# A change to a kernel

A Trainium2 kernel in Tile. Each change is traced through the code before it is run; then its result is given, and at the end why.

## The reference

~~~python
import numpy as np
import jax
import jax.numpy as jnp
def _softmax(x, axis=-1):
    return jax.nn.softmax(x, axis=axis)
def _gelu(x):
    return jax.nn.gelu(x, approximate=True)
def _silu(x):
    return jax.nn.silu(x)
def _sigmoid(x):
    return jax.nn.sigmoid(x)
def _layernorm(x, axis=-1, eps=1e-5):
    m = jnp.mean(x, axis=axis, keepdims=True)
    v = jnp.var(x, axis=axis, keepdims=True)
    return (x - m) / jnp.sqrt(v + eps)
def _scatter_add(tgt, idx, src, axis=0):
    return tgt.at[idx].add(src)
def _segment_sum(src, seg, n):
    return jax.ops.segment_sum(src, seg, n)
kernel_name = 'mk_conv_preact_d2_conv_nchw256_f5fdcb'
def setup_inputs(seed: int = 0):
    np.random.seed(seed)
    _w = jnp.asarray
    def _rec_inputs():
        import jax
        import jax.numpy as jnp
        _gk = jax.random.key(seed)
        x = -0.0002023 + 1 * jax.random.normal(jax.random.fold_in(_gk, 1), (8, 256, 56, 56), jnp.float32)
        return x
    x = _rec_inputs()
    def _L0_conv_setup():
        import jax, jax.numpy as jnp
        import numpy as np
        K = 7
        PAD = 3
        G = 16
        key = jax.random.key(seed)
        ks = jax.random.split(key, 5)
        B, C, H, W = (8, 256, 56, 56)
        Cr = C // 4
        return {'x': jax.random.normal(ks[0], (B, C, H, W), dtype=jnp.float32), 'w_reduce': jax.random.normal(ks[1], (Cr, C), dtype=jnp.float32) * 0.05, 'b_reduce': jax.random.normal(ks[2], (Cr,), dtype=jnp.float32) * 0.05, 'w_span': jax.random.normal(ks[3], (K * K * G, Cr), dtype=jnp.float32) * 0.05, 'b_span': jax.random.normal(ks[4], (K * K * G,), dtype=jnp.float32) * 0.05}
    _L0_conv_all = _L0_conv_setup()
    _L0_conv_in = {k: v for k, v in _L0_conv_all.items() if k in ('w_reduce', 'b_reduce', 'w_span', 'b_span', )}
    del _L0_conv_all
    def _L1_conv_setup():
        import jax, jax.numpy as jnp
        import numpy as np
        from jax import lax
        BN_EPS = 1e-05
        def ternary_quantize(x):
            mx, mn = (jnp.max(x), jnp.min(x))
            lo = mn + (mx - mn) / 3
            hi = mx - (mx - mn) / 3
            return jnp.where(x < lo, -1.0, jnp.where(x > hi, 1.0, 0.0)).astype(x.dtype)
        def noised_tri_conv(x, w):
            tw = w - jnp.mean(w)
            tq = ternary_quantize(tw)
            out = lax.conv_general_dilated(x, tq, window_strides=(1, 1), padding=((1, 1), (1, 1)), dimension_numbers=('NCHW', 'OIHW', 'NCHW'))
            center = tq[:, :, 1, 1]
            extra = lax.stop_gradient(jnp.einsum('bchw,oc->bohw', x, center))
            return out + extra
        def batch_norm_train(x, gamma, beta):
            mean = jnp.mean(x, axis=(0, 2, 3), keepdims=True)
            var = jnp.var(x, axis=(0, 2, 3), keepdims=True)
            xhat = (x - mean) * lax.rsqrt(var + BN_EPS)
            return xhat * gamma[None, :, None, None] + beta[None, :, None, None]
        key = jax.random.key(seed)
        k = jax.random.split(key, 7)
        C = 256
        x = jax.random.normal(k[0], (16, C, 56, 56), dtype=jnp.float32)
        w1 = jax.random.normal(k[1], (C, C, 3, 3), dtype=jnp.float32) * 0.05
        w2 = jax.random.normal(k[2], (C, C, 3, 3), dtype=jnp.float32) * 0.05
        g1 = jax.random.uniform(k[3], (C,), dtype=jnp.float32, minval=0.5, maxval=1.5)
        b1 = jax.random.normal(k[4], (C,), dtype=jnp.float32) * 0.1
        g2 = jax.random.uniform(k[5], (C,), dtype=jnp.float32, minval=0.5, maxval=1.5)
        b2 = jax.random.normal(k[6], (C,), dtype=jnp.float32) * 0.1
        return {'x': x, 'w1': w1, 'w2': w2, 'g1': g1, 'b1': b1, 'g2': g2, 'b2': b2}
    _L1_conv_all = _L1_conv_setup()
    _L1_conv_in = {k: v for k, v in _L1_conv_all.items() if k in ('w1', 'w2', 'g1', 'b1', 'g2', 'b2', )}
    del _L1_conv_all
    return {
        "x": x,
        "L0_conv_w_reduce": _L0_conv_in["w_reduce"],
        "L0_conv_b_reduce": _L0_conv_in["b_reduce"],
        "L0_conv_w_span": _L0_conv_in["w_span"],
        "L0_conv_b_span": _L0_conv_in["b_span"],
        "L1_conv_w1": _L1_conv_in["w1"],
        "L1_conv_w2": _L1_conv_in["w2"],
        "L1_conv_g1": _L1_conv_in["g1"],
        "L1_conv_b1": _L1_conv_in["b1"],
        "L1_conv_g2": _L1_conv_in["g2"],
        "L1_conv_b2": _L1_conv_in["b2"],
    }
def reference(x, L0_conv_w_reduce, L0_conv_b_reduce, L0_conv_w_span, L0_conv_b_span, L1_conv_w1, L1_conv_w2, L1_conv_g1, L1_conv_b1, L1_conv_g2, L1_conv_b2):
    import jax
    import jax.numpy as jnp
    def _L0_conv_ref(x, w_reduce, b_reduce, w_span, b_span):
        import jax, jax.numpy as jnp
        import numpy as np
        K = 7
        PAD = 3
        G = 16
        B, C, H, W = x.shape
        ker = jnp.einsum('bchw,oc->bohw', x, w_reduce) + b_reduce[None, :, None, None]
        ker = jnp.einsum('bchw,oc->bohw', ker, w_span) + b_span[None, :, None, None]
        ker = ker.reshape(B, G, 1, K * K, H, W)
        xp = jnp.pad(x, ((0, 0), (0, 0), (PAD, PAD), (PAD, PAD)))
        patches = jnp.stack([xp[:, :, i:i + H, j:j + W] for i in range(K) for j in range(K)], axis=2)
        patches = patches.reshape(B, G, C // G, K * K, H, W)
        out = (ker * patches).sum(axis=3)
        return out.reshape(B, C, H, W)
    def _L1_conv_ref(x, w1, w2, g1, b1, g2, b2):
        import jax, jax.numpy as jnp
        import numpy as np
        from jax import lax
        BN_EPS = 1e-05
        def ternary_quantize(x):
            mx, mn = (jnp.max(x), jnp.min(x))
            lo = mn + (mx - mn) / 3
            hi = mx - (mx - mn) / 3
            return jnp.where(x < lo, -1.0, jnp.where(x > hi, 1.0, 0.0)).astype(x.dtype)
        def noised_tri_conv(x, w):
            tw = w - jnp.mean(w)
            tq = ternary_quantize(tw)
            out = lax.conv_general_dilated(x, tq, window_strides=(1, 1), padding=((1, 1), (1, 1)), dimension_numbers=('NCHW', 'OIHW', 'NCHW'))
            center = tq[:, :, 1, 1]
            extra = lax.stop_gradient(jnp.einsum('bchw,oc->bohw', x, center))
            return out + extra
        def batch_norm_train(x, gamma, beta):
            mean = jnp.mean(x, axis=(0, 2, 3), keepdims=True)
            var = jnp.var(x, axis=(0, 2, 3), keepdims=True)
            xhat = (x - mean) * lax.rsqrt(var + BN_EPS)
            return xhat * gamma[None, :, None, None] + beta[None, :, None, None]
        out1 = noised_tri_conv(x, w1)
        out1 = batch_norm_train(out1, g1, b1)
        out1 = jax.nn.relu(out1)
        out2 = noised_tri_conv(out1, w2)
        out2 = batch_norm_train(out2, g2, b2)
        return jax.nn.relu(out1 + out2)
    def _gn(v, G=32, eps=1e-5):
        B_, C_, H_, W_ = v.shape
        g = v.reshape(B_, G, C_ // G, H_, W_)
        m = jnp.mean(g, axis=(2, 3, 4), keepdims=True)
        s = jnp.var(g, axis=(2, 3, 4), keepdims=True)
        return ((g - m) / jnp.sqrt(s + eps)).reshape(v.shape)
    def _ln_c(v, eps=1e-6):
        m = jnp.mean(v, axis=1, keepdims=True)
        s = jnp.var(v, axis=1, keepdims=True)
        return (v - m) / jnp.sqrt(s + eps)
    def _ln_t(v, eps=1e-5):
        m = jnp.mean(v, axis=-1, keepdims=True)
        s = jnp.var(v, axis=-1, keepdims=True)
        return (v - m) / jnp.sqrt(s + eps)
    def _to_tokens(v):
        B_, C_, H_, W_ = v.shape
        return v.reshape(B_, C_, H_ * W_).transpose(0, 2, 1)
    def _from_tokens(t, like):
        B_, C_, H_, W_ = like.shape
        return t.transpose(0, 2, 1).reshape(B_, C_, H_, W_)
    x = x + _L0_conv_ref(_gn(x), L0_conv_w_reduce, L0_conv_b_reduce, L0_conv_w_span, L0_conv_b_span)
    x = x + _L1_conv_ref(_gn(x), L1_conv_w1, L1_conv_w2, L1_conv_g1, L1_conv_b1, L1_conv_g2, L1_conv_b2)
    return x
~~~

## The kernel

This version passes the check below. Parts that the changes do not touch are left out, as marked.

~~~python
from contextlib import ExitStack
import concourse.bass as bass
import concourse.tile as tile
from concourse import mybir, bass_isa
from concourse._compat import with_exitstack
F32 = mybir.dt.float32
F32R = mybir.dt.float32r
AF = mybir.ActivationFunctionType
ALU = mybir.AluOpType
AX = mybir.AxisListType
PSUM = bass.MemoryType.PSUM
DRAM = bass.MemoryType.DRAM
P = 128
B, C, H, W = 8, 256, 56, 56
HW = H * W
CT = C // P
K, PAD, G = 7, 3, 16
KK = K * K
CR = C // 4
GN_EPS = 1e-5
BN_EPS = 1e-5
CH = P // 2
NCQ = C // CH
GQ = G // NCQ
GP = GQ // 2
HH = H // 2
NHW = HH * W
PY, PX = 3, 8
TY, TX = 10, W // PX
NP = PY * PX
NT = 2 * (TY - 1) * TX
NE = 2 * TX
QY, QX = PY + K - 1, PX + K - 1
NQ = QY * QX
LEAD = (PY - 1) * QX + PX - 1
WL = LEAD + NQ
NK = 4
NX = TX - NK
HQ = TY * PY + K - 1
RP = NK * P
SR = HH // 4
NSP = SR * QX
UNITS = ((0, 3, 0), (3, 3, 0), (6, 2, 0), (8, 4, 2), (12, 4, 1), (16, 4, 2), (20, 4, 1))
NU = GP * len(UNITS)
PER_ROW = (2, 1, 2, 1, 2, 1, 2, 1, 2, 0)
NQB = 4
QLEAD = 2
NCB = 4
NC = NHW // NCB
WT = 6
HT = H // 4 // 2
HR = 4 * HT
NH = HR * W
NM = HT * W
RAW = HR + 1
WP = W + 2
SCALE = 6.0
ORDER = (1, 2, 3, 4, 0, 5)
# ... lines 59 to 62 left out
):
    nc = tc.nc
    out = out.rearrange("b c h w -> b c (h w)")
    const = ctx.enter_context(tc.tile_pool(name="const", bufs=1))
    small = ctx.enter_context(tc.tile_pool(name="small", bufs=2))
    dram = ctx.enter_context(tc.tile_pool(name="dram", bufs=1, space=DRAM))
    def scratch(name):
        return [[dram.tile([P, HW], F32, tag=f"{name}_{b}_{t}", name=f"{name}_{b}_{t}")
                 for t in range(CT)] for b in range(B)]
    x1_d, y1_d, y2_d = scratch("x1d"), scratch("y1d"), scratch("y2d")
    wq_d = [dram.tile([P, WT * CT * 3 * C], F32, tag=f"wqd{i}", name=f"wqd{i}") for i in range(2)]
    xt_d = [[dram.tile([HQ * QX, RP], F32, tag=f"xtd{i}_{c}", name=f"xtd{i}_{c}")
             for c in range(NCQ)] for i in range(2)]
    def const_tile(shape, name):
        return const.tile(shape, F32, tag=name, name=name)
    def loaded(shape, name, src):
        t_ = const_tile(shape, name)
        nc.scalar.dma_start(t_, src)
        return t_
    grp_sb = loaded([P, P], "grp_sb", grp)
    g1_sb, b1_sb, g2_sb, b2_sb = (
# ... lines 84 to 86 left out
    nc1, nc2 = (const_tile([P, CT], name) for name in ("nc1", "nc2"))
    mv2 = const_tile([P, B, NCQ, 2], "mv2")
    gn2h = const_tile([P, B, NCQ, 2], "gn2h")
    gn2 = const_tile([P, B, CT, 2], "gn2")
    def rstd_of(var, eps, name):
        n = var.shape[1]
        ve = small.tile([P, n], F32, tag=f"rs_ve{n}", name=f"ve_{name}")
        nc.vector.tensor_scalar(ve, var, eps, None, ALU.add)
        sq = small.tile([P, n], F32, tag=f"rs_sq{n}", name=f"sq_{name}")
        nc.scalar.activation(sq, ve, AF.Sqrt)
        r0 = small.tile([P, n], F32, tag=f"rs_r0{n}", name=f"r0_{name}")
        nc.vector.reciprocal(r0, sq)
        e = small.tile([P, n], F32, tag=f"rs_e{n}", name=f"e_{name}")
# ... lines 100 to 102 left out
        r = small.tile([P, n], F32, tag=f"rs_r{n}", name=f"r_{name}")
        nc.vector.tensor_tensor(r, r0, e, ALU.mult)
        return r
    def image_stats(st, xt, j):
        nc.vector.bn_stats(st[:, j, :], xt[:, j * NC:(j + 1) * NC])
    def group_norm_params(mv, dst, psum_tile, name):
        n = mv.shape[1]
        ps = psum_tile(f"gnp_{name}")
        nc.tensor.matmul(ps[:, :2 * n], grp_sb, mv.rearrange("p n s -> p (n s)"),
                         start=True, stop=True)
        yield
        gm = small.tile([P, n, 2], F32, tag=f"gn_gm{n}", name=f"gm_{name}")
        nc.vector.tensor_copy(gm.rearrange("p n s -> p (n s)"), ps[:, :2 * n])
        d = small.tile([P, n], F32, tag=f"gn_d{n}", name=f"d_{name}")
        nc.vector.tensor_tensor(d, mv[:, :, 0], gm[:, :, 0], ALU.subtract)
        nc.vector.tensor_tensor(d, d, d, ALU.mult)
        ps2 = psum_tile(f"gnp2_{name}")
        nc.tensor.matmul(ps2[:, :n], grp_sb, d, start=True, stop=True)
        yield
        var = small.tile([P, n], F32, tag=f"gn_var{n}", name=f"var_{name}")
        nc.vector.tensor_tensor(var, ps2[:, :n], gm[:, :, 1], ALU.add)
        rs = rstd_of(var, GN_EPS, name)
        nc.vector.tensor_copy(dst[:, :, 0], rs)
        nc.vector.scalar_tensor_tensor(dst[:, :, 1], gm[:, :, 0], -1.0, rs, ALU.mult, ALU.mult)
    def batch_norm_params(stats, shift, gamma, beta, name):
        mv = small.tile([P, CT, 2], F32, tag="bn_mv", name=f"bmv_{name}")
        nc.vector.tensor_reduce(mv, stats, AX.X, ALU.add)
        nc.vector.tensor_scalar(mv, mv, 1.0 / (B * HW), None, ALU.mult)
        d = small.tile([P, CT], F32, tag="bn_d", name=f"bd_{name}")
        nc.vector.tensor_tensor(d, mv[:, :, 0], mv[:, :, 0], ALU.mult)
# ... lines 133 to 139 left out
        nc.vector.tensor_tensor(bi, beta, bi, ALU.subtract)
        return sc, bi
    def quantize(dst, w_dram, qp, psum_tile, name):
        nf = CT * 9 * C
        def col(n):
            return qp.tile([P, 1], F32, tag=n, name=f"{n}_{name}")
        ones = qp.tile([P, P], F32, tag="ones", name=f"ones_{name}")
        nc.vector.memset(ones, 1.0)
        w = qp.tile([P, 3, CT, 3, C], F32, tag="w", name=f"w_{name}")
        u = qp.tile([P, WT, CT, 3, C], F32, tag="u", name=f"u_{name}")
        g1 = qp.tile([P, CT, 3, C], F32, tag="g1", name=f"g1_{name}")
# ... lines 151 to 157 left out
        nc.vector.tensor_reduce(mn, flat, AX.X, ALU.min)
        nc.vector.tensor_scalar(mn, mn, -1.0, None, ALU.mult)
        amx, amn = col("amx"), col("amn")
        nc.gpsimd.partition_all_reduce(amx, mx, P, bass_isa.ReduceOp.max)
        nc.gpsimd.partition_all_reduce(amn, mn, P, bass_isa.ReduceOp.max)
        ps = psum_tile(f"sum_{name}")
# ... lines 164 to 176 left out
        nc.vector.tensor_tensor(hi, amx, th, ALU.subtract)
        def row(v):
            return v.rearrange("p t k o -> p (t k o)")
        g = [row(u[:, 0]), row(g1), row(u[:, WT - 1])]
# ... lines 181 to 194 left out
    def conv_phase(stack, i, src_d, norm, stats, shift, dst_d):
        wqp = stack.enter_context(tc.tile_pool(name=f"wq{i}p", bufs=1))
        wq = wqp.tile([P, WT, CT, 3, C], F32R, tag="wq", name=f"wq_{i}")
        nc.sync.dma_start(wq.rearrange("p w t k o -> p (w t k o)").bitcast(F32), wq_d[i - 1])
        pad = stack.enter_context(tc.tile_pool(name=f"pad{i}", bufs=1))
        planes = stack.enter_context(tc.tile_pool(name=f"planes{i}", bufs=8))
        wk = stack.enter_context(tc.tile_pool(name=f"wk{i}", bufs=1))
        ps_c = stack.enter_context(tc.tile_pool(name=f"ps_c{i}", bufs=4, space=PSUM))
        xp = pad.tile([P, 4, CT, HT + 1, WP], F32, tag="xp", name=f"xp_{i}")
        nc.gpsimd.memset(xp, 0.0)
        def load(n):
            b, h = n // 2, n % 2
            raws = []
            for t in range(CT):
                raw = wk.tile([P, RAW * W], F32, tag=f"raw{t}", name=f"raw{i}_{n}_{t}")
                r0 = h * (H - RAW)
                nc.sync.dma_start(raw, src_d[b][t][:, r0 * W:(r0 + RAW) * W])
                raws.append(raw)
            return raws
        def temp(name, tag, bufs):
            return wk.tile([P, CT, HT * WP], F32, tag=tag, bufs=bufs, name=name)
        def transform(n, raws, out):
# ... lines 217 to 226 left out
            def d(k):
                return xp[:, k % 4, :, k // 4:k // 4 + HT, :].rearrange("p t r w -> p t (r w)")
            def lin(dst, x, c, y):
                nc.vector.scalar_tensor_tensor(dst, x, c, y, ALU.mult, ALU.add)
            def keep(k, r):
                hi, lo = (planes.tile([P, CT, HT * WP], F32R, tag=f"pl{j}",
                                      name=f"pl{i}_{n}_{k}_{j}") for j in range(2))
                nc.scalar.copy(hi, r)
                nc.vector.tensor_tensor(lo, r, hi.bitcast(F32), ALU.subtract)
                out[k] = [v.rearrange("p t (r w) -> p t r w", w=WP) for v in (hi, lo)]
            def tmp(name):
                return temp(f"{name}{i}_{n}", "ta", 4)
            def res(k):
                return temp(f"r{k}{i}_{n}", "tr", 4)
# ... lines 241 to 274 left out
        def statistics(n, y):
            if n == 0:
                mv = small.tile([P, CT, 2], F32, tag="sh_mv", name=f"sh_mv{i}")
                for to in range(CT):
                    st = small.tile([P, 6], F32, tag=f"sh_st{to}", name=f"sh_st{i}_{to}")
# ... lines 280 to 282 left out
            for to in range(CT):
                for j, f in enumerate((AF.Identity, AF.Square)):
                    dummy = wk.tile([P, NH], F32, tag="dummy", name=f"dummy{i}_{n}_{to}_{j}")
# ... lines 286 to 291 left out
        for _ in transform(0, raws, nxt):
            pass
        raws = load(1)
        for n in range(2 * B):
# ... lines 296 to 302 left out
            y = wk.tile([P, CT, NH], F32, tag="y", bufs=2, name=f"y{i}_{n}")
            yr = [y.rearrange("p o (r k w) -> p o k r w", k=4, w=W)[:, :, k] for k in range(4)]
            def row_of(k, x, c, z, op):
                for to in range(CT):
                    nc.vector.scalar_tensor_tensor(yr[k][:, to], x[:, to], c, z[:, to],
                                                   ALU.mult, op)
            def half(name):
                return wk.tile([P, CT, HT, W], F32, tag=name, name=f"{name}{i}_{n}")
            m = {}
            for k in ORDER:
                ps = ps_c.tile([P, CT, 512], F32, tag="conv", name=f"c{i}_{n}_{k}")
                for to in range(CT):
                    c, last = 0, CT * 3 * 2 - 1
                    for t in range(CT):
                        for dx in range(3):
                            for part in cur[k]:
                                nc.tensor.matmul(
                                    ps[:, to, :NM], wq[:, k, t, dx, to * P:(to + 1) * P],
                                    part[:, t, :, dx:dx + W], start=(c == 0), stop=(c == last))
                                c += 1
                m[k] = ps[:, :, :NM].rearrange("p o (r w) -> p o r w", w=W)
                next(done, None)
                if k in (2, 4):
                    e = half("e")
                    nc.scalar.copy(e, m[k])
                if k == 2:
                    s, d = half("s"), half("d")
                    nc.vector.tensor_tensor(s, m[1], e, ALU.add)
                    nc.vector.tensor_tensor(d, m[1], e, ALU.subtract)
                elif k == 4:
                    s2, d2 = half("s2"), half("d2")
                    nc.vector.tensor_tensor(s2, m[3], e, ALU.add)
# ... lines 335 to 337 left out
                    for z, z2, c in ((s, s2, 0.5), (d, d2, 4.0)):
                        flat, flat2 = (v.rearrange("p o r w -> p (o r w)") for v in (z, z2))
                        nc.vector.scalar_tensor_tensor(flat, flat2, c, flat,
                                                       ALU.mult, ALU.subtract)
                elif k == 0:
                    row_of(0, m[0], 1.5, s, ALU.add)
                elif k == 5:
                    row_of(3, m[5], 6.0, d, ALU.add)
                next(steps, None)
            for _ in steps:
                pass
# ... lines 349 to 351 left out
        for _ in done:
            pass
    with ExitStack() as ph1:
        ps_p = ph1.enter_context(tc.tile_pool(name="ps_p", bufs=2, space=PSUM))
        ps_a = ph1.enter_context(tc.tile_pool(name="ps_a", bufs=2, space=PSUM))
        def ps_tile(name):
            return ps_p.tile([P, 2, 512], F32, tag="ps", name=name)
        def ps_flat(name):
            return ps_tile(name).rearrange("p a f -> p (a f)")
        xpool = ph1.enter_context(tc.tile_pool(name="xpool", bufs=2 * NCQ - 1))
        fix = ph1.enter_context(tc.tile_pool(name="fix", bufs=1))
        work = ph1.enter_context(tc.tile_pool(name="work", bufs=2))
        def load_x(b, c, j):
            if j == 0:
                xs[b, c] = xpool.tile([P, NHW], F32, tag="x", name=f"x_{b}_{c}")
            part = slice(j * NHW // 2, (j + 1) * NHW // 2)
            nc.sync.dma_start(xs[b, c][:, part], x[b, c, :, part])
        def gn1_stats(b, c, j):
            if j == 0:
                gst1[c] = small.tile([P, NCB, 6], F32, tag="gn_st", name=f"st_{b}_{c}")
                if c == 0:
                    mvs[b] = small.tile([P, NCQ, 2], F32, tag="gn_mv", name=f"mv_{b}")
            image_stats(gst1[c], xs[b, c], j)
            if j == NCB - 1:
                nc.vector.bn_aggr(mvs[b][:, c, :], gst1[c].rearrange("p n s -> p (n s)"))
        def params(b):
            dst = small.tile([P, NCQ, 2], F32, tag="gn1", name=f"gn1_{b}")
            yield from group_norm_params(mvs.pop(b), dst, ps_flat, f"a{b}")
            ps = ps_flat(f"br_{b}")
            for c in range(NCQ):
                nc.vector.tensor_scalar(
                    wrn[:, c, :].rearrange("p (i r) -> p i r", i=2),
                    wr[:, c, :].unsqueeze(1).to_broadcast([P, 2, CR]),
                    dst[:, c, 0:1], None, ALU.mult)
                for i in range(2):
                    nc.tensor.matmul(ps[i * CR:(i + 1) * CR, :1], wr[:CH, c, :], dst[:CH, c, 1:2],
                                     start=(c == 0), stop=(c == NCQ - 1))
            edge = small.tile([P, 2, NCQ], F32, tag="gn1e", name=f"gn1e_{b}")
            for j in range(2):
                nc.vector.tensor_scalar(edge[:, j], dst[:, :, 1], side_sb[:, j:j + 1], None, ALU.mult)
            prm[b], prm_edge[b] = dst, edge
            yield
            nc.vector.tensor_tensor(brn, br, ps[:, :1], ALU.add)
        gst1, mvs = {}, {}
        prm, prm_edge, xs = {}, {}, {}
        for c in range(NCQ):
            for j in range(2):
                load_x(0, c, j)
        def fixed(shape, name, src=None):
            t_ = fix.tile(shape, F32, tag=name, name=name)
            if src is not None:
                nc.scalar.dma_start(t_, src)
            return t_
        ident_sb = fixed([P, P], "ident_sb", ident)
        half_sb = fixed([P, 2], "half_sb", half)
        wr, wrn = fixed([P, NCQ, CR], "wr"), fixed([P, NCQ, 2 * CR], "wrn")
        br, brn = fixed([P, 1], "br"), fixed([P, 1], "brn")
        for j in range(2):
            nc.scalar.dma_start(br[j * CR:(j + 1) * CR, :], b_red)
            nc.scalar.dma_start(wr[j * CH:(j + 1) * CH], w_red.rearrange("(t p) o -> p t o", p=CH))
        wl = fixed([P, NCQ, GP, WL], "wl", w_line)
        bt = fixed([NQ, NCQ, GQ, NP], "bt", b_tile)
        kr = [fixed([P, PX, NT + (NE if py == 0 else 0)], f"kr{py}") for py in range(PY)]
        side_sb = fixed([P, 2], "side_sb", side)
        xn = fixed([P, NK, SR, QX], "xn")
        nc.gpsimd.memset(xn, 0.0)
        xe = [fixed([P, NX, HQ, QX], f"xe{i}") for i in range(2)]
# ... lines 419 to 421 left out
        for d in (d for ds in xt_d for d in ds):
            for r0, n in ((0, PAD), (PAD + HH, HQ - PAD - HH)):
                e = n * QX * RP // P
                nc.sync.dma_start(
                    bass.AP(d[:].tensor, d[:].offset + r0 * QX * RP, [[e, P], [1, e]]), zero[:, :e])
        def reduce(b, py):
            n = len(range(py, HH, PY))
            for i0 in range(0, n, TY // 2):
                m = min(TY // 2, n - i0)
                ps = ps_tile(f"pk_{b}_{py}_{i0}")
                r0 = i0 * PY + py
                for c in range(NCQ):
                    for h in range(2):
                        rows = slice(h * CH, (h + 1) * CH)
                        src = xs[b, c].rearrange("p (r w) -> p r w", w=W)
                        nc.tensor.matmul(ps[:, h, :m * W], wrn[rows, c, :],
                                         src[rows, r0:r0 + (m - 1) * PY + 1:PY, :],
                                         start=(c == 0), stop=(c == NCQ - 1))
                src = ps[:, :, :m * W].rearrange("p h (k x) -> p h x k", x=PX)
                whole = min(m, TY - 1 - i0)
                nc.scalar.activation(
                    kr[py][:, :, :NT].rearrange("p x (h k) -> p h x k", h=2)
                    [:, :, :, i0 * TX:(i0 + whole) * TX],
                    src[:, :, :, :whole * TX], AF.Identity, bias=brn)
                if whole < m:
                    nc.scalar.activation(
                        kr[py][:, :, NT:].rearrange("p x (h k) -> p h x k", h=2),
                        src[:, :, :, whole * TX:], AF.Identity, bias=brn)
        PLACES = ((PAD, 0, PX, 0), (0, PX - PAD, PAD, -1), (PAD + PX, 0, PAD, 1))
        def spread(dst, src, k0, nk, scale, bias):
            v = src.rearrange("p (r k j) -> p k r j", k=TX, j=PX)
            for x0, j0, n, d in PLACES:
                i, f = max(k0 + d, 0), min(k0 + d + nk, TX)
                nc.gpsimd.tensor_scalar(
                    dst[:, i - d - k0:f - d - k0, :, x0:x0 + n], v[:, i:f, :, j0:j0 + n],
                    scale, bias, ALU.mult, ALU.add)
        def surround(b, c):
            dst, p = xe[c % 2], prm[b]
            around = work.tile([P, 2, PAD * W], F32, tag="xa", name=f"xa_{b}_{c}")
            nc.sync.dma_start(around.rearrange("p s f -> p (s f)"), x_around[b, c])
            for part in (0, 1, None, 2, 3):
                if part is None:
                    for j, r0 in enumerate((0, PAD + HH)):
                        spread(dst[:, :, r0:r0 + PAD], around[:, j], NK, NX,
                               p[:, c, 0:1], prm_edge[b][:, j, c:c + 1])
                else:
                    r0 = part * SR
                    spread(dst[:, :, PAD + r0:PAD + r0 + SR], xs[b, c][:, r0 * W:(r0 + SR) * W],
                           NK, NX, p[:, c, 0:1], p[:, c, 1:2])
                yield
        def prep(b):
            for c in range(NCQ):
                d = xt_d[b % 2][c][:]
                def store(src, row, o=None, d=d):
                    n = src.shape[0]
                    if o is None:
                        src, to = src.rearrange("p k c -> p (k c)"), [[1, RP]]
                    else:
                        to = [[P, NK], [1, CH]]
                    nc.sync.dma_start(
                        bass.AP(d.tensor, d.offset + row * QX * RP + (o or 0), [[RP, n]] + to), src)
                for s in range(HH // SR):
                    spread(xn, xs[b, c][:, s * SR * W:(s + 1) * SR * W], 0, NK,
                           prm[b][:, c, 0:1], prm[b][:, c, 1:2])
                    yield
                    pt = ps_a.tile([P, 512], F32, tag="pt", name=f"pt_{b}_{c}_{s}")
                    for k in range(NK):
                        nc.tensor.transpose(pt[:NSP, k * P:(k + 1) * P],
                                            xn[:, k].rearrange("p r x -> p (r x)"), ident_sb)
                    stg = work.tile([P, NK, P], F32, tag="stg", name=f"stg_{b}_{c}_{s}")
                    nc.scalar.copy(stg[:NSP].rearrange("p k c -> p (k c)"), pt[:NSP, :RP])
                    tasks.append(lambda stg=stg, s=s: store(stg[:NSP], PAD + s * SR))
                    e = PAD * QX
                    if s == 0:
                        tasks.append(lambda stg=stg: store(stg[:e, :, CH:], PAD + HH, 0))
                    elif s == HH // SR - 1:
                        tasks.append(lambda stg=stg: store(stg[NSP - e:NSP, :, :CH], 0, CH))
                    yield
        tasks = []
        def transfer(n=1):
            while tasks and n:
                tasks.pop(0)()
                n -= 1
        def load_q(b, c, ty):
            q = qpool.tile([P, TX, P], F32, tag="q", name=f"q_{b}_{c}_{ty}")
            d = xt_d[b % 2][c][:]
            src = bass.AP(d.tensor, d.offset + PY * ty * QX * RP, [[RP, NQ], [1, RP]])
            nc.sync.dma_start(q[:NQ, :NK].rearrange("p k c -> p (k c)"), src)
            return q
        def transpose_q(b, c, ty):
            pt = ps_a.tile([P, 512], F32, tag="pt", name=f"ptq_{b}_{c}_{ty}")
            for k in range(NX):
                nc.tensor.transpose(
                    pt[:NQ, k * P:(k + 1) * P],
                    xe[c % 2][:, k, PY * ty:PY * ty + QY].rearrange("p r x -> p (r x)"), ident_sb)
            nc.scalar.copy(loads[b, c, ty][:NQ, NK:].rearrange("p k c -> p (k c)"),
                           pt[:NQ, :NX * P])
        def views(a):
            n = NT * GQ * NP
            return (a[:NQ, :n].rearrange("q (t f) -> q t f", t=NT),
                    a[:NQ, n:].rearrange("q (t f) -> q t f", t=NE))
        def generate(b, c, a):
            whole, rest = (v.rearrange("q t (g p) -> q g p t", g=GQ) for v in views(a))
            for u in range(NU):
                gp, (p0, n, na) = u // len(UNITS), UNITS[u % len(UNITS)]
                ps = ps_tile(f"pg_{b}_{c}_{u}")
                nt = NT + (NE if p0 < PX else 0)
                nv, g0 = n - na, 2 * gp
                order = list(range(nv, n)) + list(range(nv))
                for j in order:
                    py, px = (p0 + j) // PX, (p0 + j) % PX
                    o = LEAD - py * QX - px
                    for i in range(2):
                        rows = slice(i * CR, (i + 1) * CR)
                        if j < nv:
                            dst = ps[:NQ, i, j:nv * nt:nv]
                        else:
                            dst = ps[:NQ, i, j * nt:(j + 1) * nt]
                        nc.tensor.matmul(dst, wl[rows, c, gp, o:o + NQ], kr[py][rows, px, :],
                                         start=True, stop=True)
                for j in range(nv, n):
                    for i in range(2):
                        nc.scalar.activation(
                            whole[:, g0 + i, p0 + j], ps[:NQ, i, j * nt:(j + 1) * nt],
                            AF.Identity, bias=bt[:, c, g0 + i, p0 + j:p0 + j + 1])
                for dst, t0, t1 in ((whole, 0, NT), (rest, NT, nt)):
                    if t0 < t1:
                        nc.vector.tensor_tensor(
                            dst[:, g0:g0 + 2, p0:p0 + nv].rearrange("q g p t -> q g t p"),
                            ps[:NQ, :, t0 * nv:t1 * nv].rearrange("q i (t p) -> q i t p", p=nv),
                            bt[:, c, g0:g0 + 2, p0:p0 + nv].unsqueeze(2).to_broadcast(
                                [NQ, 2, t1 - t0, nv]),
                            ALU.add)
                if c == NCQ - 1 and b + 1 < B and gp == GP - 1 and p0 + n in (PX, 2 * PX, NP):
                    reduce(b + 1, (p0 + n) // PX - 1)
                yield
        def apply_row(b, c, a, ty):
            ps = ps_a.tile([P, 512], F32, tag="pa", name=f"pa_{b}_{c}_{ty}")
            q = loads.pop((b, c, ty))
            whole, rest = views(a)
            if ty < TY - 1:
                av, n, t0, t1 = whole, NP, ty * TX, (TY - 1 + ty) * TX
            else:
                av, n, t0, t1 = rest, PX, 0, TX
            for k in range(TX):
                for h, t in enumerate((t0, t1)):
                    for g in range(GP):
                        o = h * CH + g * 32
                        nc.tensor.matmul(ps[o:o + 32, k * 2 * n:(k + 1) * 2 * n],
                                         q[:NQ, k, o:o + 32],
                                         av[:, t + k, g * 2 * n:(g + 1) * 2 * n],
                                         start=True, stop=True)
            return ps, n
        def pick_out(b, c, ty, ps, n):
            even, odd = (ps[:, :TX * 2 * n].rearrange("c (k h p) -> c k h p", k=TX, h=2)
                         [:, :, h] for h in range(2))
            inv = work.tile([P, TX, NP], F32, tag="inv", bufs=3, name=f"inv_{b}_{c}_{ty}")
            iv = inv[:, :, :n]
            nc.scalar.activation(iv, even, AF.Copy, scale=half_sb[:, 0:1])
            nc.vector.scalar_tensor_tensor(iv, odd, half_sb[:, 1:2], iv, ALU.mult, ALU.add)
            y, m = ty * PY, n // PX
            xv = xs[b, c][:, y * W:(y + m) * W].rearrange("p (y t x) -> p y t x", t=TX, x=PX)
            nc.gpsimd.tensor_tensor(
                xv, xv, iv.rearrange("p t (y x) -> p y t x", x=PX), ALU.add)
        queue = [(b, c, ty) for b in range(B) for c in range(NCQ) for ty in range(TY)]
        loads = {}
        def prefetch():
            if queue:
                k = queue.pop(0)
                loads[k] = load_q(*k)
        def store_x1(b, c, h):
            nc.sync.dma_start(
                x1_d[b][c // 2][c % 2 * CH:(c % 2 + 1) * CH, h * NHW:(h + 1) * NHW],
                xs[b, c][h * CH:(h + 1) * CH])
        gst = {}
        def gn2_stats(b, c, ty):
            if ty == 1:
                gst[b, c] = (small.tile([P, NCB, 6], F32, tag="gn_st2", name=f"st2_{b}_{c}"), 0)
            st, j = gst[b, c]
            while j < NCB and ((j + 1) * NC <= ty * PY * W or ty == TY):
                image_stats(st, xs[b, c], j)
                j += 1
            gst[b, c] = (st, j)
            if ty == TY:
                nc.vector.bn_aggr(mv2[:, b, c, :], st.rearrange("p n s -> p (n s)"))
        newest = {}
        def pin(start=False):
            here = nc.cur_bb.bb.instructions
            fresh = []
            for i in reversed(here):
                if newest.get("all") is i:
                    break
                fresh.append(i)
            newest["all"] = here[-1]
            for i in reversed(fresh):
                if i.engine in newest and not start:
                    tc.add_manual_dep(
                        i, newest[i.engine].name,
                        mybir.DependencyInfo(mybir.DependencyClass.NoSync,
                                             mybir.DependencyReason.DATA),
                        reason="order of the text")
                newest[i.engine] = i
        for c in range(NCQ):
            for j in range(NCB):
                gn1_stats(0, c, j)
        for _ in params(0):
            pass
        for py in range(PY):
            reduce(0, py)
        for _ in prep(0):
            transfer(len(tasks))
        apool = ph1.enter_context(tc.tile_pool(name="apool", bufs=1))
        def matrices(m):
            return (apool if m % 2 == 0 else apool1).tile(
                [P, (NT * NP + NE * PX) * GQ], F32, tag=f"a{m % 2}", name=f"a_{m}")
        a_next = matrices(0)
        with tc.tile_pool(name="qp", bufs=1) as qp:
            quantize(wq_d[0], w1, qp, ps_flat, "w1")
            for _ in generate(0, 0, a_next):
                pass
            quantize(wq_d[1], w2, qp, ps_flat, "w2")
        apool1 = ph1.enter_context(tc.tile_pool(name="apool1", bufs=1))
        qpool = ph1.enter_context(tc.tile_pool(name="qpool", bufs=NQB))
        quarters = [(b, c) for b in range(B) for c in range(NCQ)]
        X_AT = (0, 1, 4, 5, 7, 8, 14, 15)
        STRIPS_AT = 23
        for _ in range(NQB):
            prefetch()
        for _ in surround(0, 0):
            pass
        rows = [(b, c, ty) for b, c in quarters for ty in range(TY)]
        for k in rows[:QLEAD]:
            transpose_q(*k)
        pin(start=True)
        last = None
        strips = iter(())
        for m, (b, c) in enumerate(quarters):
            a = a_next
            gen = iter(())
            if m + 1 < len(quarters):
                a_next = matrices(m + 1)
                gen = generate(*quarters[m + 1], a_next)
                around = surround(*quarters[m + 1])
            more = b + 1 < B
            for ty in range(TY):
                r = c * TY + ty
                if last is not None and ty in (2, 3):
                    store_x1(*last, ty - 2)
                elif more and r in X_AT:
                    load_x(b + 1, X_AT.index(r) // 2, X_AT.index(r) % 2)
                transfer(2)
                row = apply_row(b, c, a, ty)
                prefetch()
                if m * TY + ty + QLEAD < len(rows):
                    transpose_q(*rows[m * TY + ty + QLEAD])
                if more and r >= 20:
                    if r == 20:
                        norm = params(b + 1)
                    next(norm, None)
                if ty == 1 and last is not None:
                    gn2_stats(*last, TY)
                elif ty >= 2:
                    gn2_stats(b, c, ty - 1)
                if more and 4 <= r < 20:
                    gn1_stats(b + 1, (r - 4) // NCB, (r - 4) % NCB)
                pick_out(b, c, ty, *row)
                for _ in range(PER_ROW[ty]):
                    next(gen, None)
                if more and r == STRIPS_AT:
                    strips = prep(b + 1)
                next(strips, None)
                if ty % 2 == 0 and m + 1 < len(quarters):
                    next(around)
                pin()
            for _ in gen:
                pass
            last = b, c
        gn2_stats(*last, TY)
        for h in range(2):
            store_x1(*last, h)
        for _ in group_norm_params(mv2.rearrange("p b t s -> p (b t) s"),
                                   gn2h.rearrange("p b t s -> p (b t) s"), ps_flat, "gn2"):
            pass
        for h in range(2):
            rows = slice(h * CH, (h + 1) * CH)
            nc.vector.tensor_copy(gn2[rows], gn2h[rows, :, h::2, :])
    with ExitStack() as ph2:
        def norm_x1(dst, src, b, t):
            nc.scalar.activation(dst, src, AF.Identity,
                                 bias=gn2[:, b, t, 1:2], scale=gn2[:, b, t, 0:1])
        conv_phase(ph2, 1, x1_d, norm_x1, st1, nc1, y1_d)
    sc1, bi1 = batch_norm_params(st1, nc1, g1_sb, b1_sb, "bn1")
    with ExitStack() as ph3:
        def norm_y1(dst, src, b, t):
            nc.scalar.activation(dst, src, AF.Relu, bias=bi1[:, t:t + 1], scale=sc1[:, t:t + 1])
        conv_phase(ph3, 2, y1_d, norm_y1, st2, nc2, y2_d)
    sc2, bi2 = batch_norm_params(st2, nc2, g2_sb, b2_sb, "bn2")
    with tc.tile_pool(name="fin", bufs=2) as fin:
        for b in range(B):
            for t in range(CT):
                y1 = fin.tile([P, HW], F32, tag="y1", name=f"y1f_{b}_{t}")
                nc.sync.dma_start(y1, y1_d[b][t])
                y2 = fin.tile([P, HW], F32, tag="y2", name=f"y2f_{b}_{t}")
                nc.sync.dma_start(y2, y2_d[b][t])
                x1 = fin.tile([P, HW], F32, tag="x1", bufs=3, name=f"x1f_{b}_{t}")
# ... lines 727 to 732 left out
def kernel(x, L0_conv_w_reduce, L0_conv_b_reduce, L0_conv_w_span, L0_conv_b_span,
# ... lines 734 to 737 left out
    def per_channel(v):
        return np.ascontiguousarray(np.asarray(v).reshape(CT, P).T)
    def conv_weight(w):
        return np.ascontiguousarray(np.asarray(w).reshape(C, C, 9).transpose(1, 2, 0))
    def by_quarter(v):
        return np.ascontiguousarray(v.reshape(B, NCQ, CH, 2, -1).transpose(0, 1, 3, 2, 4)
                                    .reshape(B, NCQ, P, -1))
    xh = np.asarray(x)
    around = np.zeros((B, C, 2, 2, PAD, W), np.float32)
# ... lines 747 to 759 left out
    ins = {
# ... lines 761 to 772 left out
        "grp": np.tile(np.kron(np.eye(CH // 8), np.full((8, 8), 1.0 / 16.0)),
# ... lines 774 to 780 left out
    for name, a in ins.items():
        arrays[f"in_{name}"] = a
        args.append(nc.dram_tensor(f"in_{name}", a.shape, mybir.dt.from_np(a.dtype),
                                   kind="ExternalInput").ap())
    args.append(nc.dram_tensor("out_y", (B, C, H, W), F32, kind="ExternalOutput").ap())
# ... lines 786 to 790 left out
~~~

## The check

Each version is built for the chip and then run in the instruction-level simulator with its race detector on. The run must end, and the outputs must be finite and agree with the reference within bounds. A version can fail by a data race, a semaphore race, a deadlock, NaN or inf, wrong values, a read of memory that it has not written, or a refusal by the build. The simulator fills memory that was never written with NaN and refuses most reads of bytes that still belong to an earlier tile. Tile gives a tile its slot at its first write; tiles of one tag take their slots in the order in which the code first writes them, while other ready work may be reordered; a deadlock over slots is found when the kernel is built.

## Change 1, to the kernel above

~~~diff
--- before.py
+++ after.py
@@ -42,9 +42,9 @@
 NSP = SR * QX
 UNITS = ((0, 3, 0), (3, 3, 0), (6, 2, 0), (8, 4, 2), (12, 4, 1), (16, 4, 2), (20, 4, 1))
 NU = GP * len(UNITS)
-PER_ROW = (2, 1, 2, 1, 2, 1, 2, 1, 2, 0)
+PER_STEP = (3, 3, 3, 3, 2)
+NS = len(PER_STEP)
 NQB = 4
-QLEAD = 2
 NCB = 4
 NC = NHW // NCB
 WT = 6
@@ -116,6 +116,7 @@
         d = small.tile([P, n], F32, tag=f"gn_d{n}", name=f"d_{name}")
         nc.vector.tensor_tensor(d, mv[:, :, 0], gm[:, :, 0], ALU.subtract)
         nc.vector.tensor_tensor(d, d, d, ALU.mult)
+        yield
         ps2 = psum_tile(f"gnp2_{name}")
         nc.tensor.matmul(ps2[:, :n], grp_sb, d, start=True, stop=True)
         yield
@@ -356,6 +357,8 @@
         ps_a = ph1.enter_context(tc.tile_pool(name="ps_a", bufs=2, space=PSUM))
         def ps_tile(name):
             return ps_p.tile([P, 2, 512], F32, tag="ps", name=name)
+        def ps_one(name):
+            return ps_a.tile([P, 512], F32, tag="pt", name=name)
         def ps_flat(name):
             return ps_tile(name).rearrange("p a f -> p (a f)")
         xpool = ph1.enter_context(tc.tile_pool(name="xpool", bufs=2 * NCQ - 1))
@@ -376,20 +379,22 @@
                 nc.vector.bn_aggr(mvs[b][:, c, :], gst1[c].rearrange("p n s -> p (n s)"))
         def params(b):
             dst = small.tile([P, NCQ, 2], F32, tag="gn1", name=f"gn1_{b}")
-            yield from group_norm_params(mvs.pop(b), dst, ps_flat, f"a{b}")
-            ps = ps_flat(f"br_{b}")
+            yield from group_norm_params(mvs.pop(b), dst, ps_one, f"a{b}")
             for c in range(NCQ):
                 nc.vector.tensor_scalar(
                     wrn[:, c, :].rearrange("p (i r) -> p i r", i=2),
                     wr[:, c, :].unsqueeze(1).to_broadcast([P, 2, CR]),
                     dst[:, c, 0:1], None, ALU.mult)
-                for i in range(2):
-                    nc.tensor.matmul(ps[i * CR:(i + 1) * CR, :1], wr[:CH, c, :], dst[:CH, c, 1:2],
-                                     start=(c == 0), stop=(c == NCQ - 1))
             edge = small.tile([P, 2, NCQ], F32, tag="gn1e", name=f"gn1e_{b}")
             for j in range(2):
                 nc.vector.tensor_scalar(edge[:, j], dst[:, :, 1], side_sb[:, j:j + 1], None, ALU.mult)
             prm[b], prm_edge[b] = dst, edge
+            yield
+            ps = ps_one(f"br_{b}")
+            for c in range(NCQ):
+                for i in range(2):
+                    nc.tensor.matmul(ps[i * CR:(i + 1) * CR, :1], wr[:CH, c, :], dst[:CH, c, 1:2],
+                                     start=(c == 0), stop=(c == NCQ - 1))
             yield
             nc.vector.tensor_tensor(brn, br, ps[:, :1], ALU.add)
         gst1, mvs = {}, {}
@@ -484,7 +489,7 @@
                     spread(xn, xs[b, c][:, s * SR * W:(s + 1) * SR * W], 0, NK,
                            prm[b][:, c, 0:1], prm[b][:, c, 1:2])
                     yield
-                    pt = ps_a.tile([P, 512], F32, tag="pt", name=f"pt_{b}_{c}_{s}")
+                    pt = ps_one(f"pt_{b}_{c}_{s}")
                     for k in range(NK):
                         nc.tensor.transpose(pt[:NSP, k * P:(k + 1) * P],
                                             xn[:, k].rearrange("p r x -> p (r x)"), ident_sb)
@@ -496,7 +501,6 @@
                         tasks.append(lambda stg=stg: store(stg[:e, :, CH:], PAD + HH, 0))
                     elif s == HH // SR - 1:
                         tasks.append(lambda stg=stg: store(stg[NSP - e:NSP, :, :CH], 0, CH))
-                    yield
         tasks = []
         def transfer(n=1):
             while tasks and n:
@@ -509,7 +513,7 @@
             nc.sync.dma_start(q[:NQ, :NK].rearrange("p k c -> p (k c)"), src)
             return q
         def transpose_q(b, c, ty):
-            pt = ps_a.tile([P, 512], F32, tag="pt", name=f"ptq_{b}_{c}_{ty}")
+            pt = ps_one(f"ptq_{b}_{c}_{ty}")
             for k in range(NX):
                 nc.tensor.transpose(
                     pt[:NQ, k * P:(k + 1) * P],
@@ -595,7 +599,7 @@
                 xs[b, c][h * CH:(h + 1) * CH])
         gst = {}
         def gn2_stats(b, c, ty):
-            if ty == 1:
+            if (b, c) not in gst:
                 gst[b, c] = (small.tile([P, NCB, 6], F32, tag="gn_st2", name=f"st2_{b}_{c}"), 0)
             st, j = gst[b, c]
             while j < NCB and ((j + 1) * NC <= ty * PY * W or ty == TY):
@@ -630,6 +634,7 @@
             reduce(0, py)
         for _ in prep(0):
             transfer(len(tasks))
+        transfer(len(tasks))
         apool = ph1.enter_context(tc.tile_pool(name="apool", bufs=1))
         def matrices(m):
             return (apool if m % 2 == 0 else apool1).tile(
@@ -643,55 +648,58 @@
         apool1 = ph1.enter_context(tc.tile_pool(name="apool1", bufs=1))
         qpool = ph1.enter_context(tc.tile_pool(name="qpool", bufs=NQB))
         quarters = [(b, c) for b in range(B) for c in range(NCQ)]
-        X_AT = (0, 1, 4, 5, 7, 8, 14, 15)
-        STRIPS_AT = 23
+        rows = [(b, c, ty) for b, c in quarters for ty in range(TY)]
+        STATS_AT, PARAMS_AT, STRIPS_AT = 2, 10, 12
         for _ in range(NQB):
             prefetch()
         for _ in surround(0, 0):
             pass
-        rows = [(b, c, ty) for b, c in quarters for ty in range(TY)]
-        for k in rows[:QLEAD]:
+        for k in rows[:NQB]:
             transpose_q(*k)
         pin(start=True)
         last = None
-        strips = iter(())
+        strips = norm = iter(())
         for m, (b, c) in enumerate(quarters):
             a = a_next
-            gen = iter(())
+            gen = around = iter(())
             if m + 1 < len(quarters):
                 a_next = matrices(m + 1)
                 gen = generate(*quarters[m + 1], a_next)
                 around = surround(*quarters[m + 1])
             more = b + 1 < B
-            for ty in range(TY):
-                r = c * TY + ty
-                if last is not None and ty in (2, 3):
-                    store_x1(*last, ty - 2)
-                elif more and r in X_AT:
-                    load_x(b + 1, X_AT.index(r) // 2, X_AT.index(r) % 2)
+            for s in range(NS):
+                n = c * NS + s
+                if more and n == PARAMS_AT:
+                    norm = params(b + 1)
+                if more and n == STRIPS_AT:
+                    strips = prep(b + 1)
+                if more and n < 2 * NCQ:
+                    load_x(b + 1, n // 2, n % 2)
                 transfer(2)
-                row = apply_row(b, c, a, ty)
-                prefetch()
-                if m * TY + ty + QLEAD < len(rows):
-                    transpose_q(*rows[m * TY + ty + QLEAD])
-                if more and r >= 20:
-                    if r == 20:
-                        norm = params(b + 1)
-                    next(norm, None)
-                if ty == 1 and last is not None:
+                step = [(ty, apply_row(b, c, a, ty)) for ty in (2 * s, 2 * s + 1)]
+                for _ in step:
+                    prefetch()
+                if last is not None and s == 0:
+                    for h in range(2):
+                        store_x1(*last, h)
+                next(norm, None)
+                if last is not None and s == 1:
                     gn2_stats(*last, TY)
-                elif ty >= 2:
-                    gn2_stats(b, c, ty - 1)
-                if more and 4 <= r < 20:
-                    gn1_stats(b + 1, (r - 4) // NCB, (r - 4) % NCB)
-                pick_out(b, c, ty, *row)
-                for _ in range(PER_ROW[ty]):
+                if s > 0:
+                    gn2_stats(b, c, 2 * s)
+                if more and STATS_AT <= n < STATS_AT + 2 * NCQ:
+                    for j in range(2 * (n - STATS_AT), 2 * (n - STATS_AT) + 2):
+                        gn1_stats(b + 1, j // NCB, j % NCB)
+                for ty, row in step:
+                    pick_out(b, c, ty, *row)
+                for _ in range(PER_STEP[s]):
                     next(gen, None)
-                if more and r == STRIPS_AT:
-                    strips = prep(b + 1)
+                for k in rows[(m * NS + s) * 2 + NQB:(m * NS + s) * 2 + NQB + 2]:
+                    transpose_q(*k)
                 next(strips, None)
-                if ty % 2 == 0 and m + 1 < len(quarters):
-                    next(around)
+                for _ in range((2, 2, 1, 0, 0)[s]):
+                    next(around, None)
+                next(norm, None)
                 pin()
             for _ in gen:
                 pass
~~~

### Trace

1. Hunks in order.
- `PER_ROW` becomes `PER_STEP` (sum 14), `NS` = 5; `QLEAD` goes.
- `group_norm_params` gains a `yield` before `ps2`.
- `ps_one`: a one-bank tile of tag "pt" in `ps_a` (2 slots).
- `params` uses `ps_one`; the bias matmuls move behind a new `yield`.
- `prep` uses `ps_one` and loses its trailing `yield`.
- `transpose_q` uses `ps_one` (same tag as before).
- `gn2_stats` allocates on first use of (b, c).
- A final `transfer(len(tasks))` follows `prep(0)`.
- Main loop: two rows per step; new timing for `load_x` (tag "x", 7 slots), `store_x1`, stats, `norm`, `strips`, `around`, `transpose_q` (tag "q", 4 slots; `xe`). `pin()` chains each engine in text order.

2. PSUM. `ps_p` takes 2 × 2 banks, `ps_a` "pt" 2 and "pa" 2: 8 banks, unchanged. `ps[:, :2 * n]` with n = 4 is 8 columns of the 512.

3. Generator counts. NU = GP × 7 = 2 × 7 = 14 = sum of `PER_STEP`. `surround` yields 5 times and (2, 2, 1, 0, 0) sums to 5; the last part is issued before its yield. `prep` has 4 × 4 = 16 strips, one yield each.

4. `strips` progress in the main loop. `strips = prep(b + 1)` is set at n = 12, and `next(strips, None)` runs once per step. For b = 0, n = 12..19 gives 8 calls. Call 1 spreads strip (c 0, s 0). Call k finishes strip k−2 (counting from 0) and spreads strip k−1. After 8 calls, strips 0..6 are transposed: quarter 0 whole, quarter 1 s = 0..2. The old code yielded twice per strip, once per row, from r = 23: 17 calls by r = 39, then continuing into the next image. The new generator also continues: image 1, n = 0..8 makes calls 9..17, and it is replaced only at n = 12. So call 8+1+n occurs at step n of image 1 and finishes strip n+7.

5. When `xt_d` is read. `prefetch` runs 4 rows ahead: step (m, s) loads rows 10m + 2s + 4 and +5. Row (1, 0, 0), index 40, loads at m = 3, s = 3 (n = 18). Its strip stores: strip 3 finishes at call 5 (n = 16). Tasks of quarter 0 are 2, 1, 1, 2 at n = 13..16, each drained by `transfer(2)` one step later, the last at n = 17. That is before n = 18.
Quarter 1: strips 4..7 finish at n = 17, 18, 19 and image 1 n = 0; last stores at image 1 n = 1. Row (1, 1, 0), index 50, loads at m = 4, s = 3, n = 3. In time.
Quarter 2: strips 8..11 finish at n = 1..4, stored by n = 5; first load at n = 8. Quarter 3: strips 12..15 at n = 5..8, stored by n = 9; first load at n = 13. All loads follow their stores in the text.
`prep` reads `xs[1, c]` before `pick_out` changes it: quarter 1 is last spread at n = 19 of image 0, quarter 2 at n = 3 (changed from n = 10), quarter 3 at n = 7. Fine.

6. `norm` timing. `params` has yields: 3 in `group_norm_params`, 2 of its own. Calls: n = 10 (two), n = 11 (two), n = 12 (two). Stats run n = 2..9, so `mvs[b+1]` is complete. Call 4 (end of n = 11) writes `dst`, `wrn`, `prm`; `prep` first reads `prm` at n = 12. Call 5 makes the bias matmuls, call 6 writes `brn`. `reduce(b + 1)` is issued in `generate` of c = 3, running during quarter c = 2 (n = 10..14), at gp = 1: u = 9 (p0+n = 8), u = 11, u = 13. Units by step: s0 0-2, s1 3-5, s2 6-8, s3 9-11. So the first `reduce` is at n = 13, after `brn` at n = 12. In order.

7. "pt" slots around `norm`. At n = 10 call 1 writes `gnp`; two `transpose_q` follow in the step; the reader `tensor_copy(gm...)` comes in call 2 at the step's end, on VectorE. `ptq` A takes the other slot and is freed by `nc.scalar.copy`; `ptq` B can reuse A's slot, since slots come from a free pool. The strip tile at n = 12 (none on call 1) and `br` behave likewise. A held tile leaves one slot circulating, each freed by its ScalarE copy; no cycle is forced.

8. "q" slots. Four tiles live; `apply_row` pops two, two `prefetch` follow, and their slots are freed by matmuls earlier in the text. `transpose_q` index (5m+s)·2+4 matches the rows just loaded.

9. `xe` timing. Does `surround(m+1)` complete the rows before the transposes? Rows of quarter m+1 are transposed at s = 3 (ty 0, 1) and s = 4, after s = 2 finishes `around`. `xe[(c+1) % 2]` is written from s = 0 of quarter m; its last readers, quarter m−1, were transposed at (m−1, s = 2). For the next image, `surround(b+1, 0)` at n = 15 finds `prm[b+1]` set.

10. "pa" slots. Two `apply_row` take both; `pick_out` frees them later in the same step. "inv" has 3 slots, two per step.

11. "x" slots, 7. Live at the start of image b ≥ 1: four of b, plus (b−1, 3) until its store and final stats. `load_x(b+1, c, 0)` is at n = 0, 2, 4, 6.
Image 0: four live; n = 0, 2, 4 bring 7. n = 6 needs a release: `xs[0, 0]` is stored at n = 5 and last read by `gn2_stats(*last, TY)` at n = 6, later in the text than `load_x` at n = 6. The sync queue is pinned: `load_x` at n = 6 waits for that VectorE stats instruction. What does it depend on? VectorE order: everything of n ≤ 5, then `next(norm)` (empty), then the `bn_stats`. Nothing on VectorE in n = 6 precedes it. It needs `pick_out` of n = 4 on GpSimd only. n = 5 work depends on sync instructions issued before `load_x` of n = 6. So the release arrives and the wait ends.
Image 1: n = 0 has (0, 3) and four of image 1 live, plus (0, 1), (0, 2) released earlier; the load makes 6. (0, 3) is released at n = 1; n = 2 gives 6, n = 4 gives 7, n = 6 repeats the case above. Leftover `prep` reads of `xs[1, 0]` ended in image 0.

12. `gn2_stats`. `gn2_stats(b, c, 2s)` precedes this step's `pick_out`, so rows 0..2s−1 (6s image rows) are done; the test (j+1)·392 ≤ 2s·168 matches. s = 2 gives j = 0, s = 3 j = 1, s = 4 j = 2, TY gives j = 3. At s = 1 the old tile is aggregated before the new one is first written at s = 2; 2 slots suffice. `store_x1` at s = 0 follows all `pick_out` of the last quarter.

13. "stg", 2 slots: one per step, its stores drained next step, before the tile after next. In `prep(0)` the added `transfer` drains the last strip's two tasks. `gn1_stats` j for c = (n−2)/2 follows both half loads (n = 2c, 2c+1); "gn1" slots: `prm[b+1]` needs `prm[b−1]` free, long done.

14. Forecast. No fault is found. The riskiest points are the eighth "x" tile at n = 6, closed by `gn2_stats(*last, TY)` standing first on VectorE in that step, and the held "pt" tiles across two transposes, closed by the `nc.scalar.copy` that frees each `ptq`. A build deadlock over slots remains the main residual risk. The version is expected to pass.

Verdict before the run: it passes the check (chance of passing: 66 in 100).

### Result

The version produced NaN or inf.

~~~text
NonfiniteError: xtd0_0_113 has 21504 nan elements, 33.33333333333333%
~~~

## Trying a fix

The message finds 21504 NaN, one third, in `xtd0_0`. One `load_q` reads NQ × RP = 126 × 512 = 64512 elements, so 42 rows of 512, three image rows, are unwritten. With strips of SR = 7 rows from row PAD = 3, this fits `ty` = 6: it reads rows 18 to 26, and rows 24 to 26 belong to strip 3. In `prep` the queued lambdas look up `store` only when called. Removing the trailing `yield` lets the generator enter the next quarter and redefine `store` before strip 3's tasks run, so they write to the next quarter's `xt_d`; `d=d` protects only each function. Steps 4 and 5 counted stores without their destination. A repair can bind `store` when the task is queued. Doing so in all three lambdas keeps one `yield` per strip, here and in the main loop.

~~~diff
--- before.py
+++ after.py
@@ -496,10 +496,10 @@
                     stg = work.tile([P, NK, P], F32, tag="stg", name=f"stg_{b}_{c}_{s}")
                     nc.scalar.copy(stg[:NSP].rearrange("p k c -> p (k c)"), pt[:NSP, :RP])
-                    tasks.append(lambda stg=stg, s=s: store(stg[:NSP], PAD + s * SR))
+                    tasks.append(lambda stg=stg, s=s, store=store: store(stg[:NSP], PAD + s * SR))
                     e = PAD * QX
                     if s == 0:
-                        tasks.append(lambda stg=stg: store(stg[:e, :, CH:], PAD + HH, 0))
+                        tasks.append(lambda stg=stg, store=store: store(stg[:e, :, CH:], PAD + HH, 0))
                     elif s == HH // SR - 1:
-                        tasks.append(lambda stg=stg: store(stg[NSP - e:NSP, :, :CH], 0, CH))
+                        tasks.append(lambda stg=stg, store=store: store(stg[NSP - e:NSP, :, :CH], 0, CH))
         tasks = []
         def transfer(n=1):
~~~

Each task now keeps the function of its own quarter, so strip 3 and its border copy reach the right `xt_d` tile even after the loop moves on. The patch adds no instruction, tile or wait. What may still show is a fault that the NaN hid, but not a deadlock over the eighth "x" tile at n = 6, whose slot is freed by VectorE statistics later in the same step, or over the "pt" slots held by `norm`, since a deadlock over slots is found when the kernel is built. Both orders appear free of a cycle, so a pass is likely. Chance of passing: 86 in 100.

The patched version passed the check.

The run confirms that the late lookup of `store` was the fault, and that the orders for "x" and "pt" feared in the forecast hold in this check; the patched version was not run on a chip. The patch cures the fault and gives up nothing. The `s == 0` lambda needed no change, being drained before any rebinding, and no run tested it alone. Step 4 counts strips; the stores are counted in step 5 only.

## Why change 1 failed

The rule is Python's: a name that a lambda takes from its enclosing function is looked up at the call, while a default argument is fixed at the definition. Before the change, the trailing `yield` let `transfer` drain strip 3's tasks before the next `def store`. A chip would be harmed too (not run): it would read unwritten DRAM for quarter 0, and quarters 1 and 2 would hold the previous quarter's last strip.

The trace in hindsight. Step 1 noted that `prep` "loses its trailing `yield`", but no step asked what that `yield` had ordered. Step 5 followed the timing alone: "Tasks of quarter 0 are 2, 1, 1, 2 at n = 13..16, each drained by `transfer(2)` one step later". Those counts hold, but the step assumed that each task writes its own quarter's tensor, so "All loads follow their stores in the text" is false for strip 3 of quarters 0, 1 and 2; for quarter 3 it holds, since no later `def store` follows in that generator.

Step 4 held the clue: "Call k finishes strip k−2 (counting from 0) and spreads strip k−1". Call 5 therefore passes a `def store` with tasks still queued.

Step 13 checked `prep(0)` at its end alone ("drains the last strip's two tasks"), which is true for c = 3, and skipped the boundaries after c = 0, 1 and 2, where the same fault strikes first. The patched version leaves all of this timing as it was.

To carry over. When a `yield` is removed or moved in a generator that queues closures for later, list every name those closures look up at call time and check whether the generator rebinds one (a loop variable or an inner `def`) before the queue is drained, above all at the boundary of the outer loop.
